# A change to a kernel

A Trainium2 kernel in raw Bass. Each change is traced through the code before it is run; then its result is given, and at the end why.

## The inputs

The reference program's inputs, by name, type and shape:

~~~text
x: float32 [64, 128, 384]
adj: int32 [64, 128, 128]
L0_gnn_W1: float32 [384, 384]
L0_gnn_b1: float32 [384]
L0_gnn_W2: float32 [384, 384]
L0_gnn_b2: float32 [384]
L0_gnn_W3: float32 [384, 384]
L0_gnn_b3: float32 [384]
L0_gnn_W4: float32 [384, 384]
L0_gnn_b4: float32 [384]
L0_ffn_weight_t: int8 [384, 384]
L0_ffn_bias: float32 [384]
~~~

## The kernel

This version passes the check below. Parts that the changes do not touch are left out, as marked.

~~~python
from contextlib import ExitStack
import concourse.bass as bass
from concourse import mybir
ALU = mybir.AluOpType
ACT = mybir.ActivationFunctionType
AX = mybir.AxisListType
F32 = mybir.dt.float32
F16 = mybir.dt.float16
BF16 = mybir.dt.bfloat16
I32 = mybir.dt.int32
U32 = mybir.dt.uint32
EPS = 1e-5
SCALE = 28.0
NEG = -1e9
KEEP = 3e38
ACT_SCALE = 0.02
EFF_SCALE = ACT_SCALE * 0.01
MAGIC = 1.5 * 2.0**23
XS = 16.0
PS = 4096.0
DIA, NOSELF, PRIOR = range(3)
BY_Y, BY_A, BY_V = range(3)
TINY = 1e-20
class Step:
    def __init__(self, eng, value, peeled):
        self.value = value
        self.peeled = peeled
        self.plus = {k: max(0, value + k) if peeled else value + k for k in (-2, -1, 0, 1, 2)}
        if not peeled:
            for k in self.plus:
                eng.compute_val(self.plus[k])
    def __add__(self, k):
        return self.plus[k]
    def __sub__(self, k):
        return self.plus[-k]
def build(nc, x, adj, W1, b1, W2, b2, W3, b3, W4, b4, Wq, bias, out):
    B, P, D = x.shape
    G = 4
    NG = B // G
    C = D // P
    Y2 = D + 1
    assert P == 128 and D % P == 0 and B % (2 * G) == 0 and D < 512
    with ExitStack() as ctx:
        def sb(name, shape, dt=F32):
            return ctx.enter_context(nc.sbuf_tensor(name, shape, dt))
        def sem(name):
            return ctx.enter_context(nc.semaphore(name))
        def sems(name, n):
            return [sem(f"{name}{i}") for i in range(n)]
        ps = ctx.enter_context(nc.psum_tensor("ps", [P, 8, 512], F32))
        ring_w = [ps[:, 4 + i, :] for i in range(4)]
        u_bank = [ps[:, i, :].bitcast(BF16) for i in (0, 1)]
        q_bank = [ps[:, i, :] for i in (2, 1, 3)]
        pt_bank = [ps[:, i, :] for i in (3, 0)]
        ft_bank = [ps[:, i, :].bitcast(F16) for i in (0, 2)]
        gt_bank = [ps[:, i, :] for i in (2, 1)]
        xt_bank = [ps[:, i, :] for i in (0, 1, 2)]
        s_bank = ps[:, 3, :]
        w_in = sb("w_in", [P, 4, C, D + 1])
        wq_in = sb("wq_in", [P, C, D // 4], I32)
        wq = sb("wq", [P, C, D], BF16)
        b9 = sb("b9", [3 * C, P])
        bcol = sb("bcol", [P, 3, C])
        brow = sb("brow", [P, 3, D])
        bwide = sb("bwide", [P, 2, C, P])
        w4t = sb("w4t", [P, C, D])
        a32 = sb("a32", [P, C, D + 1])
        c32 = sb("c32", [P, D + 1])
        c_col = sb("c_col", [P, C])
        c_diag = sb("c_diag", [P, C, P])
        b3w4 = sb("b3w4", [P, D])
        y32 = sb("y32", [P, C, 2 * D])
        a_hi = sb("a_hi", [P, C, D], F16)
        a_lo = sb("a_lo", [P, C, D], F16)
        yw_hi = sb("yw_hi", [P, C, 2 * D + 2], F16)
        yw_lo = sb("yw_lo", [P, C, 2 * D + 2], F16)
        ident = sb("ident", [P, P])
        ident16 = sb("ident16", [P, P], F16)
        identb = sb("identb", [P, P], BF16)
        wmax = sb("wmax", [P, 3 * C + 2])
        wmax_all = sb("wmax_all", [P, 3 * C + 2])
        top = sb("top", [P, 3])
        pow2 = sb("pow2", [P, 3])
# ... lines 84 to 87 left out
        c_s = sb("c_s", [P, C])
        k_att = sb("k_att", [P, 1])
        k_neg = sb("k_neg", [P, 1])
        neg_s = sb("neg_s", [P, 1])
        six_s = sb("six_s", [P, 1])
        k_out = sb("k_out", [P, 1])
        b34 = sb("b34", [P, D])
        mhalf = sb("mhalf", [P, G])
        x_t = sb("x_t", [P, 2, G, D])
        adj_t = sb("adj_t", [P, 2, G, P], I32)
        st1 = sb("st1", [P, G, 6])
        mv1 = sb("mv1", [P, G, 2])
        ve1 = sb("ve1", [P, G])
        rs1 = sb("rs1", [P, G])
        mr1 = sb("mr1", [P, G])
        nm1 = sb("nm1", [P, G])
        xn = sb("xn", [P, G, D])
        xb = sb("xb", [P, 2, G, D])
        xt_hi = sb("xt_hi", [P, 2, C, G * P], F16)
        xt_lo = sb("xt_lo", [P, 2, C, G * P], F16)
        q_hi = sb("q_hi", [P, C, G * P], F16)
        q_lo = sb("q_lo", [P, C, G * P], F16)
        y_hi = sb("y_hi", [P, 2, G, 2 * D + 2], F16)
        y_lo = sb("y_lo", [P, 2, G, 2 * D + 2], F16)
        keep0 = sb("keep0", [P, 2, G, P])
        keep1 = sb("keep1", [P, G, P])
        bound = sb("bound", [P, 2, G, P])
        masked = sb("masked", [P, 3, G, P])
        mx = sb("mx", [P, 2, G])
        mx_prior = sb("mx_prior", [P, G])
        rsum_hl = sb("rsum_hl", [P, G])
        r2 = sb("r2", [P, G])
        attmax = sb("attmax", [P, 2, G])
        ebias = sb("ebias", [P, 3, G])
        allm = sb("allm", [P, G])
        ex = sb("ex", [P, 3, G, P])
        esum = sb("esum", [P, 3, G])
        rsum = sb("rsum", [P, 3, G])
        rr = sb("rr", [P, G])
        u = sb("u", [P, G, P])
        fexp = sb("fexp", [P, G, P])
        f2 = sb("f2", [P, G, P])
        fsum = sb("fsum", [P, G])
        rf = sb("rf", [P, G])
        fn = sb("fn", [P, G, P])
        pn = sb("pn", [P, G, P])
        f_hl = sb("f_hl", [P, 2, G, P], F16)
        ft_hl = sb("ft_hl", [P, 2, G, P], F16)
        pt_hi = sb("pt_hi", [P, G * P], F16)
        pt_lo = sb("pt_lo", [P, G * P], F16)
        gt_hi = sb("gt_hi", [P, G * P], F16)
        gt_lo = sb("gt_lo", [P, G * P], F16)
        x1 = sb("x1", [P, 2, G, D])
        st2 = sb("st2", [P, G, 6])
        mv2 = sb("mv2", [P, G, 2])
        ve2 = sb("ve2", [P, G])
        rs2 = sb("rs2", [P, G])
# ... lines 145 to 148 left out
        flat_w = w_in[:].rearrange("p n c d -> p (n c d)")
        o_t = flat_w[:, 0:2 * G * D].rearrange("p (s g d) -> p s g d", s=2, g=G)
        v2 = flat_w[:, 2 * G * D:3 * G * D].rearrange("p (g d) -> p g d", g=G)
        w_loaded = sems("w_loaded", 2)
# ... lines 153 to 172 left out
        v_ready = sem("v_ready")
        scales_ready = sem("scales_ready")
        a_hi_ready = sem("a_hi_ready")
        a_ready = sem("a_ready")
        b34_ready = sem("b34_ready")
        x_loaded = sems("x_loaded", 2)
        adj_loaded = sems("adj_loaded", 2)
        stored = sems("stored", 2)
        st1_done, mv1_done, ve1_done, rs1_done, mr1_done, nm1_done = (
            sem(n) for n in ("st1_done", "mv1_done", "ve1_done", "rs1_done", "mr1_done", "nm1_done"))
        xn_done = sem("xn_done")
        xb_done = sem("xb_done")
        xt_ps = sems("xt_ps", C)
        xt_hi_done = sems("xt_hi_done", C)
        xt_lo_done = sems("xt_lo_done", C)
        y_ps = sems("y_ps", 2 * G)
        y_hi_done = sems("y_hi_done", 2 * G)
        y_lo_done = sems("y_lo_done", 2 * G)
        q_ps = sems("q_ps", C)
        q_hi_done = sems("q_hi_done", C)
        q_lo_done = sems("q_lo_done", C)
        s_ps = sem("s_ps")
        keep_done = sem("keep_done")
        bound_done = sem("bound_done")
        masked_done, mx_done, rhl_done, r2_done, attmax_done, ebias_done = (
            sem(n) for n in ("masked_done", "mx_done", "rhl_done", "r2_done", "attmax_done", "ebias_done"))
        scores_read = sem("scores_read")
        mx_prior_done = sem("mx_prior_done")
        pbias_done = sem("pbias_done")
        ex_done = sems("ex_done", 3)
        rsum_done = sem("rsum_done")
        rsum2_done = sem("rsum2_done")
        rr_done = sem("rr_done")
        u_done = sem("u_done")
        fexp_done = sem("fexp_done")
        f2_done = sem("f2_done")
        rf_done = sem("rf_done")
        fn_done = sem("fn_done")
        pn_done = sem("pn_done")
        f_hi_done = sem("f_hi_done")
        f_lo_done = sem("f_lo_done")
        pt_ps = sem("pt_ps")
        ft_ps = sem("ft_ps")
        pt_hi_done = sem("pt_hi_done")
        pt_lo_done = sem("pt_lo_done")
        ft_done = sem("ft_done")
        gt_ps = sem("gt_ps")
        gt_hi_done = sem("gt_hi_done")
        gt_lo_done = sem("gt_lo_done")
        o_ps = sems("o_ps", G)
# ... lines 223 to 232 left out
        z_ps = sems("z_ps", G)
        x1b_done = sem("x1b_done")
        out_done = sems("out_done", G)
        x_dram = x.rearrange("(k g) n d -> k n g d", g=G)
        adj_dram = adj.rearrange("(k g) n m -> k n g m", g=G)
        out_dram = out.rearrange("(k g) n d -> k n g d", g=G)
        def steps(eng, step):
            for t in range(4):
                step(Step(eng, t, True), t % 2, t >= 1, t >= 2)
            with eng.Fori(0, (NG - 6) // 2) as i:
                for half in (0, 1):
                    step(Step(eng, 2 * i + (4 + half), False), half, True, True)
            step(Step(eng, NG - 2, True), NG % 2, True, True)
        def last(eng):
            return [Step(eng, NG + k, True) for k in (-1, 0, 1)]
        def slot_count(t, half, ahead):
            odd = (half + ahead) % 2
            if t.peeled:
                return 16 * ((t.value + ahead - odd) // 2 + 1)
            return (t.value + (ahead - odd + 2)) * 8
        block = ctx.enter_context(nc.Block())
        @block.sync
        def _(sp):
            def load_x(t, half, ahead):
                g, slot = t.value + ahead, (half + ahead) % 2
                sp.dma_start(x_t[:, slot], x_dram[g] if isinstance(g, int) else
                             x_dram[bass.ds(g, 1)].rearrange("k n g d -> (k n) g d")
                             ).then_inc(x_loaded[slot], 16)
            def load_adj(t, half, ahead):
                g, slot = t.value + ahead, (half + ahead) % 2
                sp.dma_start(adj_t[:, slot], adj_dram[g] if isinstance(g, int) else
                             adj_dram[bass.ds(g, 1)].rearrange("k n g m -> (k n) g m")
                             ).then_inc(adj_loaded[slot], 16)
            def load(t, half, ahead):
                load_x(t, half, ahead)
                load_adj(t, half, ahead)
            def load_w(n, w):
                sp.dma_start(w_in[:, n, :, 0:D], w.rearrange("(c p) d -> p c d", p=P)
                             ).then_inc(w_loaded[n], 16)
# ... lines 272 to 279 left out
            for n, row in enumerate((b3, b4, bias)):
                sp.dma_start(brow[:, n, :], row.rearrange("(a d) -> a d", a=1).to_broadcast([P, D])
                             ).then_inc(b_loaded, 16)
            load(first, 0, 1)
            sp.dma_start(wq_in[:], Wq.rearrange("(c p) m -> p c m", p=P)).then_inc(wq_loaded, 16)
            def step(t, half, b, c):
                if not (t.peeled and t.value + 2 >= NG):
                    sp.wait_ge(xb_done, t + 1)
                    sp.wait_ge(keep_done, t + 1)
                    sp.wait_ge(masked_done, t + 1)
                    load(t, half, 2)
                if c:
# ... lines 292 to 294 left out
                    dst = out_dram[g] if isinstance(g, int) else \
                        out_dram[bass.ds(g, 1)].rearrange("k n g d -> (k n) g d")
                    sp.dma_start(dst, o_t[:, half]).then_inc(stored[half], 16)
            def finish():
                for g in (NG - 3, NG - 2):
                    for i in range(G):
                        sp.wait_ge(out_done[i], g + 1)
                    sp.dma_start(out_dram[g], o_t[:, g % 2]).then_inc(stored[g % 2], 16)
                for i in range(G):
                    sp.wait_ge(out_done[i], NG)
                    sp.dma_start(out_dram[NG - 1, :, i], o_t[:, 1, i]).then_inc(stored[1], 16)
                sp.wait_ge(stored[0], 16 * (NG // 2))
                sp.wait_ge(stored[1], 16 * (NG // 2 + G - 1))
# ... lines 308 to 310 left out
        def _(pe):
            def prep():
                bank = [0]
                def take():
                    i = bank[0]
                    if i >= 8:
                        pe.wait_ge(prep_sb, i - 7)
                    bank[0] += 1
                    return ps[:, i % 8, :]
                def summed(acc, width, stationary, moving):
                    for k in range(C):
                        mm = pe.matmul(acc[:, 0:width], stationary(k), moving(k),
                                       start=(k == 0), stop=(k == C - 1))
                    mm.then_inc(prep_pe, 1)
# ... lines 325 to 353 left out
            def product(acc, pairs, opens=True, closes=True):
                for n, (st, mv) in enumerate(pairs):
                    mm = pe.matmul(acc, st, mv, start=(opens and n == 0), stop=(closes and n == len(pairs) - 1))
                return mm
            def transpose_x(chunk):
                for i in range(G):
                    mm = pe.transpose(xt_bank[chunk][:, P * i:P * (i + 1)],
                                      xn[:, i, P * chunk:P * (chunk + 1)], ident[:])
                mm.then_inc(xt_ps[chunk], 1)
            def y_unit(half, n):
                i, second = divmod(n, 2)
                lo, hi = (D, D + Y2) if second else (0, D)
                cols, rows = slice(lo, hi), slice(P * i, P * (i + 1))
                pairs = []
                for k in range(C):
                    pairs += [(xt_hi[:, half, k, rows], yw_hi[:, k, cols]),
                              (xt_hi[:, half, k, rows], yw_lo[:, k, cols]),
                              (xt_lo[:, half, k, rows], yw_hi[:, k, cols])]
                product(ring_w[n % 4][:, 0:hi - lo], pairs).then_inc(y_ps[n], 1)
            def q_unit(half, j):
                cols = slice(P * j, P * (j + 1))
                pairs = []
                for k in range(C):
                    pairs += [(a_hi[:, k, cols], xt_hi[:, half, k, :]), (a_hi[:, k, cols], xt_lo[:, half, k, :]),
                              (a_lo[:, k, cols], xt_hi[:, half, k, :])]
                product(q_bank[j], pairs).then_inc(q_ps[j], 1)
            def z_unit(i):
                product(ring_w[i][:, 0:D], [(xqt[:, i, k, :], wq[:, k, :]) for k in range(C)]
                        ).then_inc(z_ps[i], 1)
            def o_pairs(half, i):
                rows = slice(P * i, P * (i + 1))
                ys = 1 - half
                one, two = slice(0, D), slice(D, 2 * D)
                return ([(ft_hl[:, 0, i, :], y_hi[:, ys, i, one]), (ft_hl[:, 0, i, :], y_lo[:, ys, i, one]),
                         (ft_hl[:, 1, i, :], y_hi[:, ys, i, one])],
                        [(gt_hi[:, rows], y_hi[:, ys, i, two]), (gt_hi[:, rows], y_lo[:, ys, i, two]),
                         (gt_lo[:, rows], y_hi[:, ys, i, two])])
            def o_unit(half, i):
                f_pairs, pf_pairs = o_pairs(half, i)
                product(ring_w[i][:, 0:D], f_pairs + pf_pairs).then_inc(o_ps[i], 1)
            def transposes_x(t, b):
                pe.wait_ge(xn_done, t + 2)
                pe.wait_ge(ft_done, t + 0)
                transpose_x(0)
                pe.wait_ge(q_lo_done[1], t + 1)
                transpose_x(1)
                if b:
                    pe.wait_ge(gt_lo_done, t + 0)
                else:
                    pe.wait_ge(q_lo_done[0], t + 1)
                transpose_x(2)
            def quantised_t(h):
                for i in range(2):
                    for k in range(C):
                        mm = pe.transpose(u_bank[h][:, P * (C * i + k):P * (C * i + k + 1)],
                                          xq[:, 2 * h + i, P * k:P * (k + 1)], identb[:])
                mm.then_inc(xqt_ps[h], 1)
            def p_t(t, late=0):
                pe.wait_ge(pn_done, t + 0)
                for i in range(G):
                    mm = pe.transpose(pt_bank[late][:, P * i:P * (i + 1)], pn[:, i, :], ident[:])
                mm.then_inc(pt_ps, 1)
            def f_t(t, late=0):
                pe.wait_ge(f_lo_done, t + 0)
                for h in range(2):
                    for i in range(G):
                        mm = pe.transpose(ft_bank[late][:, P * (G * h + i):P * (G * h + i + 1)],
                                          f_hl[:, h, i, :], ident16[:])
                mm.then_inc(ft_ps, 1)
            def pf_t(t, late=0):
                pe.wait_ge(pt_lo_done, t + 0)
                for i in range(G):
                    rows = slice(P * i, P * (i + 1))
                    mm = product(gt_bank[late][:, rows], [
                        (f_hl[:, 0, i, :], pt_hi[:, rows]), (f_hl[:, 0, i, :], pt_lo[:, rows]),
                        (f_hl[:, 1, i, :], pt_hi[:, rows])])
                mm.then_inc(gt_ps, 1)
            def scores(t, half):
                pe.wait_ge(q_lo_done[2], t + 1)
                for i in range(G):
                    rows = slice(P * i, P * (i + 1))
                    pairs = []
                    for k in range(C):
                        pairs += [(q_hi[:, k, rows], xt_hi[:, half, k, rows]),
                                  (q_hi[:, k, rows], xt_lo[:, half, k, rows]),
                                  (q_lo[:, k, rows], xt_hi[:, half, k, rows])]
                    mm = product(s_bank[:, rows], pairs)
                mm.then_inc(s_ps, 1)
# ... lines 442 to 468 left out
            def z_units(t, units):
                for n in units:
                    pe.wait_ge(xqt_done[n // 2], t - 1)
                    pe.wait_ge(y_lo_done[4 + n], t + 1)
                    z_unit(n)
            def o_units(t, half, c):
                pe.wait_ge(ft_done, t + 0)
                pe.wait_ge(gt_lo_done, t + 0)
                pe.wait_ge(y_lo_done[2 * G - 1], t + 0)
                for n in range(G):
                    if c:
                        pe.wait_ge(out_done[n], t - 1)
                    else:
                        pe.wait_ge(y_lo_done[4 + n], t + 1)
                    o_unit(half, n)
            def step(t, half, b, c):
# ... lines 485 to 489 left out
                if b:
                    pe.wait_ge(scores_read, t + 0)
                    p_t(t)
                    if c:
# ... lines 494 to 506 left out
            def finish():
# ... lines 508 to 510 left out
                q_unit(1, 1)
                pe.wait_ge(scores_read, t + 0)
                q_unit(1, 2)
                pe.wait_ge(xqt_done[0], t - 1)
# ... lines 515 to 557 left out
        def _(act):
# ... lines 559 to 561 left out
            def prep():
                n = [0]
                def copy(dst):
                    acc = ps[:, n[0] % 8, 0:dst.shape[-1]]
                    act.wait_ge(prep_pe, n[0] + 1)
                    n[0] += 1
                    nc.scalar.activation(dst, acc, ACT.Copy).then_inc(prep_sb, 1)
# ... lines 569 to 575 left out
                act.wait_ge(prep_pe, 2 * C + 1)
                nc.scalar.activation(w_in[:, 1, :, D], ps[:, 2 * C, C:2 * C], ACT.Copy)
                copy(bcol[:].rearrange("p n c -> p (n c)"))
                for i in range(C):
# ... lines 580 to 593 left out
                    wq_in[:].rearrange("p c d -> p (c d)").bitcast(mybir.dt.int8), ACT.Copy
                    ).then_inc(wq_ready, 1)
                act.wait_ge(scales_ready, 1)
                nc.scalar.activation(a_hi[:], a32[:, :, 0:D], ACT.Copy,
                                     scale=w_scale[:, BY_A:BY_A + 1]).then_inc(a_hi_ready, 1)
            def bounds(t, half):
                act.wait_ge(keep_done, t + 1)
                act.wait_ge(scores_read, t + 0)
                nc.scalar.activation(bound[:, 0], keep0[:, half], ACT.Identity, bias=neg_s[:], scale=KEEP)
                nc.scalar.activation(bound[:, 1], keep1[:], ACT.Identity, bias=neg_s[:],
                                     scale=KEEP).then_inc(bound_done, 1)
            def y_high(t, half, n):
                i, second = divmod(n, 2)
                lo, hi = (D, D + Y2) if second else (0, D)
                act.wait_ge(y_ps[n], t + 1)
                nc.scalar.activation(y_hi[:, half, i, lo:hi], ring_w[n % 4][:, 0:hi - lo],
                                     ACT.Copy).then_inc(y_hi_done[n], 1)
            def exps(t, kind):
                for i in range(G):
                    ins = nc.scalar.activation(ex[:, kind, i], masked[:, kind, i], ACT.Exp,
                                               bias=ebias[:, kind, i:i + 1], scale=k_att[:],
                                               accum_out=esum[:, kind, i:i + 1])
                ins.then_inc(ex_done[kind], 1)
            def exps_att(t, kind):
                act.wait_ge(ebias_done, t + 0)
                ex_used, esum_used = {DIA: (u_done, rsum2_done), NOSELF: (pn_done, rsum_done)}[kind]
                act.wait_ge(ex_used, t - 1)
                act.wait_ge(esum_used, t - 1)
                exps(t, kind)
            def xt_high(t, half):
                act.wait_ge(s_ps, t + 0)
                for k in range(C):
                    act.wait_ge(xt_ps[k], t + 2)
                    nc.scalar.activation(xt_hi[:, 1 - half, k, :], xt_bank[k], ACT.Copy
                                         ).then_inc(xt_hi_done[k], 1)
            def q_high(t, j):
                act.wait_ge(q_ps[j], t + 1)
                if j == 0:
                    act.wait_ge(s_ps, t + 0)
                nc.scalar.activation(q_hi[:, j, :], q_bank[j], ACT.Identity,
                                     bias=c_s[:, j:j + 1]).then_inc(q_hi_done[j], 1)
            def exp_fused(t):
                act.wait_ge(u_done, t + 0)
                act.wait_ge(rr_done, t + 0)
                act.wait_ge(f2_done, t - 1)
                for i in range(G):
                    ins = nc.scalar.activation(fexp[:, i], u[:, i], ACT.Exp, scale=rr[:, i:i + 1])
                ins.then_inc(fexp_done, 1)
            def exp_prior(t):
                act.wait_ge(pbias_done, t + 1)
                act.wait_ge(u_done, t + 0)
                act.wait_ge(rsum2_done, t + 0)
                exps(t, PRIOR)
            def norm50(half, graphs, closes=True):
                for i in graphs:
                    ins = nc.scalar.activation(v2[:, i], x1[:, half, i], ACT.Identity,
                                               bias=nm2[:, i:i + 1], scale=rs2[:, i:i + 1])
                if closes:
                    ins.then_inc(v2_done, 1)
            def quantised_sb(t):
                act.wait_ge(z_ps[G - 1], t - 2)
                for h in range(2):
                    act.wait_ge(xqt_ps[h], t - 1)
                    nc.scalar.activation(
                        xqt[:, 2 * h:2 * h + 2].rearrange("p g c m -> p (g c m)"),
                        u_bank[h][:, 0:2 * D], ACT.Copy).then_inc(xqt_done[h], 1)
            def f_high(t):
                act.wait_ge(fn_done, t + 0)
                act.wait_ge(gt_ps, t - 1)
                act.wait_ge(ft_ps, t - 1)
                nc.scalar.activation(f_hl[:, 0], fn[:], ACT.Copy, scale=PS).then_inc(f_hi_done, 1)
            def p_t_high(t, late=0):
                act.wait_ge(pt_ps, t + 0)
                nc.scalar.activation(pt_hi[:], pt_bank[late], ACT.Copy, scale=PS).then_inc(pt_hi_done, 1)
            def f_t_sb(t, late=0):
                act.wait_ge(ft_ps, t + 0)
                act.wait_ge(o_ps[G - 1], t - 1)
                nc.scalar.activation(ft_hl[:].rearrange("p h g m -> p (h g m)"),
                                     ft_bank[late], ACT.Copy).then_inc(ft_done, 1)
            def pf_t_high(t, late=0):
                act.wait_ge(gt_ps, t + 0)
                nc.scalar.activation(gt_hi[:], gt_bank[late], ACT.Copy, scale=1.0 / PS
                                     ).then_inc(gt_hi_done, 1)
            def to_q0(t, half, b, c):
# ... lines 678 to 685 left out
                if b:
                    exps_att(t, DIA)
                y_high(t, half, 3)
                y_high(t, half, 4)
                if b:
                    exps_att(t, NOSELF)
                y_high(t, half, 5)
                if b:
# ... lines 694 to 702 left out
            def step(t, half, b, c):
                to_q0(t, half, b, c)
                if b:
                    p_t_high(t)
                    f_t_sb(t)
                q_high(t, 1)
                if b:
                    pf_t_high(t)
                q_high(t, 2)
                xt_high(t, half)
                exp_prior(t)
# ... lines 714 to 743 left out
        def _(dve):
            chained = [0]
            def chain(ins):
                chained[0] += 1
                ins.then_inc(prep_chain, 1)
                dve.wait_ge(prep_chain, chained[0])
            def stats1(t, half, ahead, i):
                if i == 0:
                    dve.wait_ge(nm1_done, t + ahead)
                    dve.wait_ge(x_loaded[(half + ahead) % 2], slot_count(t, half, ahead))
                ins = nc.vector.bn_stats(st1[:, i], x_t[:, (half + ahead) % 2, i])
                if i == G - 1:
                    ins.then_inc(st1_done, 1)
            def means1(t, ahead):
                dve.wait_ge(ident_ready, 1)
                dve.wait_ge(st1_done, t + (ahead + 1))
                for i in range(G):
                    ins = nc.vector.bn_aggr(mv1[:, i], st1[:, i])
                ins.then_inc(mv1_done, 1)
            def keeps(t, half):
                dve.wait_ge(adj_loaded[half], slot_count(t, half, 0))
                dve.wait_ge(bound_done, t + 0)
                nc.vector.tensor_scalar(keep0[:, half], adj_t[:, half], 0.0, None, ALU.not_equal)
                nc.vector.tensor_scalar(keep1[:], adj_t[:, half], 1.0, None, ALU.not_equal
                                        ).then_inc(keep_done, 1)
            def prep():
                chain(nc.vector.memset(mhalf[:], -0.5))
                def greatest(n, src):
                    return nc.vector.tensor_reduce(wmax[:, n:n + 1], src, AX.X, ALU.max,
                                                   apply_absolute_value=True)
# ... lines 774 to 777 left out
                for n, src in enumerate((0, 2)):
                    nc.vector.tensor_copy(bwide[:, n], bcol[:, src].rearrange("p (c o) -> p c o", o=1)
                                          .to_broadcast([P, C, P])).then_inc(bwide_ready, 1)
                first = Step(dve, 0, True)
                for i in range(G):
                    stats1(first, 0, 0, i)
                means1(first, 0)
                for i in range(C):
                    dve.wait_ge(prep_sb, 2 + 2 * C + i)
                    ins = greatest(C + i, y32[:, i, D:2 * D])
                ins.then_inc(y_max_ready, 1)
                def scales(lo, hi):
                    chain(nc.vector.tensor_scalar(top[:, lo:hi], top[:, lo:hi], TINY, None, ALU.max))
                    chain(nc.vector.tensor_scalar(pow2[:, lo:hi].bitcast(U32), top[:, lo:hi].bitcast(U32),
                                                  0x7F800000, None, ALU.bitwise_and))
                    chain(nc.vector.reciprocal(rpow2[:, lo:hi], pow2[:, lo:hi]))
                    return nc.vector.tensor_scalar(w_scale[:, lo:hi], rpow2[:, lo:hi], 4.0, None, ALU.mult)
                dve.wait_ge(y_max_shared, 1)
                chain(nc.vector.tensor_reduce(top[:, BY_Y:BY_Y + 1], wmax_all[:, 0:2 * C], AX.X, ALU.max))
                scales(BY_Y, BY_Y + 1).then_inc(y_scale_ready, 1)
                for i in range(C):
                    dve.wait_ge(yw_hi_ready, i + 1)
                    ins = nc.vector.scalar_tensor_tensor(
                        yw_lo[:, i, 0:2 * D], y32[:, i], w_scale[:, BY_Y:BY_Y + 1], yw_hi[:, i, 0:2 * D],
                        ALU.mult, ALU.subtract)
                ins.then_inc(yw_ready, 1)
                for i in range(C):
                    dve.wait_ge(prep_sb, 2 + 3 * C + i)
# ... lines 806 to 811 left out
                nc.vector.tensor_copy(top[:, BY_V:BY_V + 1], wmax_all[:, 3 * C + 1:3 * C + 2])
                chain(nc.vector.tensor_reduce(top[:, BY_A:BY_A + 1], wmax_all[:, 2 * C:3 * C + 1], AX.X,
                                              ALU.max))
                chain(scales(BY_A, BY_V + 1))
                pow_a, rpow_a = pow2[:, BY_A:BY_A + 1], rpow2[:, BY_A:BY_A + 1]
                scale_a, scale_v = w_scale[:, BY_A:BY_A + 1], w_scale[:, BY_V:BY_V + 1]
                chain(nc.vector.tensor_scalar(yw_hi[:, :, 2 * D], a32[:, :, D], scale_v, None, ALU.mult))
                nc.vector.scalar_tensor_tensor(yw_lo[:, :, 2 * D], a32[:, :, D], scale_v,
                                               yw_hi[:, :, 2 * D], ALU.mult, ALU.subtract
                                               ).then_inc(v_ready, 1)
                chain(nc.vector.tensor_tensor(c_diag[:], c32[:, 0:D].rearrange("p (c m) -> p c m", c=C),
                                              ident[:].rearrange("p (o m) -> p o m", o=1)
                                              .to_broadcast([P, C, P]), ALU.mult))
                chain(nc.vector.tensor_reduce(c_col[:], c_diag[:], AX.X, ALU.add))
                units = SCALE * XS * XS * 4.0
                nc.vector.tensor_scalar(r_k[:], pow2[:, BY_V:BY_V + 1], XS / units, None, ALU.mult)
                nc.vector.tensor_scalar(k_att[:], pow_a, 1.0 / units, None, ALU.mult)
                nc.vector.tensor_scalar(k_neg[:], pow_a, -1.0 / units, None, ALU.mult)
                nc.vector.tensor_scalar(neg_s[:], rpow_a, NEG * units, None, ALU.mult)
                nc.vector.tensor_scalar(six_s[:], rpow_a, 6.0 * units, None, ALU.mult)
                nc.vector.tensor_scalar(k_out[:], pow2[:, BY_Y:BY_Y + 1], 1.0 / (4.0 * XS * PS), None, ALU.mult)
# ... lines 833 to 836 left out
                dve.wait_ge(b_loaded, 16 * 3)
                chain(nc.vector.tensor_tensor(b34[:], b3w4[:], brow[:, 0, :], ALU.add))
                nc.vector.tensor_tensor(b34[:], b34[:], brow[:, 1, :], ALU.add).then_inc(b34_ready, 1)
                dve.wait_ge(scales_ready, 1)
            def a_low():
                dve.wait_ge(a_hi_ready, 1)
                nc.vector.scalar_tensor_tensor(a_lo[:], a32[:, :, 0:D], w_scale[:, BY_A:BY_A + 1], a_hi[:],
                                               ALU.mult, ALU.subtract).then_inc(a_ready, 1)
            def y_low(t, half, n):
                i, second = divmod(n, 2)
                lo, hi = (D, D + Y2) if second else (0, D)
                dve.wait_ge(y_hi_done[n], t + 1)
                nc.vector.tensor_tensor(y_lo[:, half, i, lo:hi], ring_w[n % 4][:, 0:hi - lo],
                                        y_hi[:, half, i, lo:hi], ALU.subtract).then_inc(y_lo_done[n], 1)
            def final(t, half, n):
                dve.wait_ge(z_ps[n], t - 1)
                nc.vector.scalar_tensor_tensor(o_t[:, half, n], ring_w[n][:, 0:D], EFF_SCALE,
                                               o_t[:, half, n], ALU.mult, ALU.add).then_inc(out_done[n], 1)
            def x1_rows(t, half, n):
                dve.wait_ge(o_ps[n], t + 0)
                nc.vector.scalar_tensor_tensor(x1[:, 1 - half, n], ring_w[n][:, 0:D], k_out[:],
                                               xb[:, 1 - half, n], ALU.mult, ALU.add).then_inc(x1_done[n], 1)
            def row_stats(t, prev, n, closes=False):
                dve.wait_ge(x1_done[n], t + 0)
                ins = nc.vector.bn_stats(st2[:, n], x1[:, prev, n])
                if closes:
                    ins.then_inc(st2_done, 1)
            def q_low(t, j):
                dve.wait_ge(q_hi_done[j], t + 1)
                nc.vector.scalar_tensor_tensor(q_lo[:, j, :], q_bank[j], c_s[:, j:j + 1],
                                               q_hi[:, j, :], ALU.add, ALU.subtract).then_inc(q_lo_done[j], 1)
            def xt_low(t, half):
                for k in range(C):
                    dve.wait_ge(xt_hi_done[k], t + 2)
                    nc.vector.tensor_tensor(xt_lo[:, 1 - half, k, :], xt_bank[k],
                                            xt_hi[:, 1 - half, k, :], ALU.subtract
                                            ).then_inc(xt_lo_done[k], 1)
            def row_terms(t, prev):
                dve.wait_ge(ebias_done, t - 1)
                nc.vector.tensor_tensor(rsum_hl[:], y_hi[:, prev, :, 2 * D], y_lo[:, prev, :, 2 * D],
                                        ALU.add).then_inc(rhl_done, 1)
                dve.wait_ge(rhl_done, t + 0)
                nc.vector.scalar_tensor_tensor(r2[:], rsum_hl[:], r_k[:], beta_s[:].to_broadcast([P, G]),
                                               ALU.mult, ALU.add).then_inc(r2_done, 1)
            def masked_scores(t, prev, between=None):
                row_terms(t, prev)
                dve.wait_ge(s_ps, t + 0)
                dve.wait_ge(ex_done[DIA], t - 1)
                dve.wait_ge(ex_done[NOSELF], t - 1)
                sc = s_bank.rearrange("p (g m) -> p g m", g=G)
                nc.vector.tensor_tensor(masked[:, DIA], sc, bound[:, 0], ALU.min)
                nc.vector.tensor_tensor(masked[:, NOSELF], sc, bound[:, 1], ALU.min
                                        ).then_inc(scores_read, 1)
                if between:
                    between()
                dve.wait_ge(scores_read, t + 0)
                nc.vector.tensor_reduce(mx[:], masked[:, DIA:NOSELF + 1], AX.X, ALU.max).then_inc(mx_done, 1)
                dve.wait_ge(r2_done, t + 0)
                dve.wait_ge(mx_done, t + 0)
                r2_twice = r2[:].rearrange("p (o g) -> p o g", o=1).to_broadcast([P, 2, G])
                nc.vector.scalar_tensor_tensor(attmax[:], mx[:], k_att[:], r2_twice, ALU.mult, ALU.add
                                               ).then_inc(attmax_done, 1)
                dve.wait_ge(attmax_done, t + 0)
                nc.vector.tensor_tensor(ebias[:, DIA:NOSELF + 1], r2_twice, attmax[:], ALU.subtract
                                        ).then_inc(ebias_done, 1)
            def prior(t, half):
                dve.wait_ge(bound_done, t + 1)
                dve.wait_ge(ex_done[PRIOR], t + 0)
                nc.vector.scalar_tensor_tensor(masked[:, PRIOR], adj_t[:, half], six_s[:], bound[:, 0],
                                               ALU.mult, ALU.min).then_inc(masked_done, 1)
                dve.wait_ge(masked_done, t + 1)
                nc.vector.tensor_reduce(mx_prior[:], masked[:, PRIOR], AX.X, ALU.max
                                        ).then_inc(mx_prior_done, 1)
                dve.wait_ge(mx_prior_done, t + 1)
                nc.vector.tensor_tensor(allm[:], mx_prior[:], neg_s[:].to_broadcast([P, G]), ALU.is_le)
                nc.vector.tensor_tensor(ebias[:, PRIOR], mx_prior[:], k_neg[:].to_broadcast([P, G]), ALU.mult
                                        ).then_inc(pbias_done, 1)
            def clip(graphs):
                lo, hi = graphs
                nc.vector.tensor_scalar(v2[:, lo:hi], v2[:, lo:hi], 127.0, -128.0, ALU.min, ALU.max
                                        ).then_inc(vc_done, 1)
            def quantise(graphs):
                lo, hi = graphs
                nc.vector.tensor_scalar(xq[:, lo:hi], v2[:, lo:hi], MAGIC, -MAGIC, ALU.add, ALU.add
                                        ).then_inc(xq_done, 1)
            def sums_dia_prior(t):
                dve.wait_ge(ex_done[DIA], t + 0)
                dve.wait_ge(ex_done[PRIOR], t + 0)
                dve.wait_ge(fexp_done, t - 1)
                nc.vector.reciprocal(rsum[:, DIA], esum[:, DIA])
                nc.vector.reciprocal(rsum[:, PRIOR], esum[:, PRIOR]).then_inc(rsum2_done, 1)
            def sums_product(t):
                dve.wait_ge(rsum2_done, t + 0)
                nc.vector.tensor_tensor(rr[:], rsum[:, DIA], rsum[:, PRIOR], ALU.mult).then_inc(rr_done, 1)
            def sums_noself(t):
                dve.wait_ge(ex_done[NOSELF], t + 0)
                dve.wait_ge(pn_done, t - 1)
                nc.vector.reciprocal(rsum[:, NOSELF], esum[:, NOSELF]).then_inc(rsum_done, 1)
            def fusion(t, prev):
                dve.wait_ge(fexp_done, t + 0)
                dve.wait_ge(fn_done, t - 1)
                for i in range(G):
                    ins = nc.vector.scalar_tensor_tensor(f2[:, i], keep0[:, prev, i], allm[:, i:i + 1],
                                                         fexp[:, i], ALU.max, ALU.mult,
                                                         accum_out=fsum[:, i:i + 1])
                ins.then_inc(f2_done, 1)
                dve.wait_ge(f2_done, t + 0)
                nc.vector.reciprocal(rf[:], fsum[:]).then_inc(rf_done, 1)
            def f_low(t):
                dve.wait_ge(f_hi_done, t + 0)
                nc.vector.scalar_tensor_tensor(f_hl[:, 1], fn[:], PS, f_hl[:, 0], ALU.mult,
                                               ALU.subtract).then_inc(f_lo_done, 1)
            def p_t_low(t, late=0):
                dve.wait_ge(pt_hi_done, t + 0)
                nc.vector.scalar_tensor_tensor(pt_lo[:], pt_bank[late], PS, pt_hi[:], ALU.mult,
                                               ALU.subtract).then_inc(pt_lo_done, 1)
            def pf_t_low(t, late=0):
                dve.wait_ge(gt_hi_done, t + 0)
                nc.vector.scalar_tensor_tensor(gt_lo[:], gt_bank[late], 1.0 / PS, gt_hi[:], ALU.mult,
                                               ALU.subtract).then_inc(gt_lo_done, 1)
            def means2(count, graphs):
                dve.wait_ge(ident_ready, 1)
                dve.wait_ge(st2_done, count)
                for i in graphs:
                    ins = nc.vector.bn_aggr(mv2[:, i], st2[:, i])
                ins.then_inc(mv2_done, 1)
            def to_q0(t, half, b, c, ahead):
                prev = 1 - half
# ... lines 965 to 1005 left out
            def step(t, half, b, c):
                prev = 1 - half
                to_q0(t, half, b, c, True)
                if c:
                    dve.wait_ge(x1b_done, t - 1)
                    final(t, half, 0)
                    final(t, half, 1)
# ... lines 1013 to 1023 left out
                if b:
                    dve.wait_ge(xb_done, t + 0)
                    dve.wait_ge(ve2_done, t - 1)
                    dve.wait_ge(mr2_done, t - 1)
# ... lines 1028 to 1036 left out
            def finish():
# ... lines 1038 to 1042 left out
                p_t_low(t, 1)
                dve.wait_ge(x1b_done, t - 1)
                masked_scores(t1, 1, lambda: pf_t_low(t, 1))
                dve.wait_ge(xb_done, t + 0)
                dve.wait_ge(ve2_done, t - 1)
                dve.wait_ge(mr2_done, t - 1)
# ... lines 1049 to 1067 left out
                pf_t_low(t1, 1)
                dve.wait_ge(xb_done, t1 + 0)
                dve.wait_ge(ve2_done, t1 - 1)
                dve.wait_ge(mr2_done, t1 - 1)
# ... lines 1072 to 1086 left out
                for h in range(2):
# ... lines 1088 to 1091 left out
                    quantise((2 * h, 2 * h + 2))
                    dve.wait_ge(x1b_done, t1 - 1)
                    final(t1, 0, 2 * h)
                    final(t1, 0, 2 * h + 1)
                for n in range(G):
                    dve.wait_ge(x1b_done, t2 - 1 + n // 2)
                    final(t2, 1, n)
            prep()
            steps(dve, step)
            finish()
        @block.gpsimd
        def _(pool):
            nc.gpsimd.memset(ident[:], 0.0).then_inc(ident_zero, 1)
            pool.wait_ge(ident_zero, 1)
            nc.gpsimd.affine_select(out=ident[:], in_=ident[:], compare_op=ALU.not_equal, fill=1.0, base=0,
                                    pattern=[[-1, P]], channel_multiplier=1).then_inc(ident_ready, 1)
            def norm_coefficients(mv, ve, rs, mr, nm, mv_done, ve_done, rs_done, mr_done, nm_done, scale,
                                  count, graphs=(0, G)):
                cols = slice(*graphs)
                pool.wait_ge(ident_ready, 1)
                pool.wait_ge(mv_done, count)
                nc.gpsimd.tensor_scalar(ve[:, cols], mv[:, cols, 1], scale**-2, EPS * scale**-2, ALU.mult, ALU.add
                                        ).then_inc(ve_done, 1)
                pool.wait_ge(ve_done, count)
                nc.gpsimd.tensor_tensor(rs[:, cols], ve[:, cols], mhalf[:, cols], ALU.pow).then_inc(rs_done, 1)
                pool.wait_ge(rs_done, count)
                nc.gpsimd.tensor_tensor(mr[:, cols], mv[:, cols, 0], rs[:, cols], ALU.mult).then_inc(mr_done, 1)
                pool.wait_ge(ident_ready, 1)
                pool.wait_ge(mr_done, count)
                nc.gpsimd.tensor_scalar(nm[:, cols], mr[:, cols], -1.0, 0.0, ALU.mult, ALU.add).then_inc(nm_done, 1)
            def coefficients1(t, ahead):
                norm_coefficients(mv1, ve1, rs1, mr1, nm1, mv1_done, ve1_done, rs1_done, mr1_done, nm1_done, XS,
                                  t + (ahead + 1))
            def normalise(t, half, ahead):
                pool.wait_ge(ident_ready, 1)
                pool.wait_ge(nm1_done, t + (ahead + 1))
                for k in range(C):
                    pool.wait_ge(xt_ps[k], t + ahead)
                for i in range(G):
                    ins = nc.gpsimd.tensor_scalar(xn[:, i], x_t[:, (half + ahead) % 2, i], rs1[:, i:i + 1],
                                                  nm1[:, i:i + 1], ALU.mult, ALU.add)
                ins.then_inc(xn_done, 1)
            def coefficients2(t, count, graphs):
                pool.wait_ge(ident_ready, 1)
                pool.wait_ge(v2_done, t - 2)
                norm_coefficients(mv2, ve2, rs2, mr2, nm2, mv2_done, ve2_done, rs2_done, mr2_done, nm2_done,
                                  1.0 / ACT_SCALE, count, graphs)
            def x1_bias(half, graphs):
                lo, hi = graphs
                nc.gpsimd.tensor_tensor(
                    o_t[:, half, lo:hi], x1[:, half, lo:hi], brow[:, 2, :].rearrange("p (o d) -> p o d", o=1)
                    .to_broadcast([P, hi - lo, D]), ALU.add).then_inc(x1b_done, 1)
            def exps_product(t):
                pool.wait_ge(ex_done[DIA], t + 0)
                pool.wait_ge(ex_done[PRIOR], t + 0)
                pool.wait_ge(fexp_done, t - 1)
                nc.gpsimd.tensor_tensor(u[:], ex[:, DIA], ex[:, PRIOR], ALU.mult).then_inc(u_done, 1)
            def p_norm(t):
                pool.wait_ge(rsum_done, t + 0)
                pool.wait_ge(pt_ps, t - 1)
                nc.gpsimd.tensor_tensor(pn[:], ex[:, NOSELF], rsum[:, NOSELF].rearrange("p (g o) -> p g o", o=1)
                                        .to_broadcast([P, G, P]), ALU.mult).then_inc(pn_done, 1)
            def f_norm(t):
                pool.wait_ge(rf_done, t + 0)
                pool.wait_ge(f_lo_done, t - 1)
                nc.gpsimd.tensor_tensor(fn[:], f2[:], rf[:].rearrange("p (g o) -> p g o", o=1)
                                        .to_broadcast([P, G, P]), ALU.mult).then_inc(fn_done, 1)
            def x_bias(t, half):
                for n in range(G):
                    pool.wait_ge(x1_done[n], t - 1)
                nc.gpsimd.tensor_tensor(
                    xb[:, half], x_t[:, half], b34[:].rearrange("p (o d) -> p o d", o=1)
                    .to_broadcast([P, G, D]), ALU.add).then_inc(xb_done, 1)
            def to_f(t, half, b, c):
                if c:
                    coefficients2(t, t - 1, (0, G))
                    if not (t.peeled and t.value < 4):
                        pool.wait_ge(stored[half], slot_count(t, half, -4))
                    x1_bias(half, (0, G))
                if b:
                    exps_product(t)
                    p_norm(t)
                    f_norm(t)
            def step(t, half, b, c):
                to_f(t, half, b, c)
                coefficients1(t, 1)
                normalise(t, half, 1)
                x_bias(t, half)
            def finish():
                t, t1, t2 = last(pool)
                to_f(t, 1, True, True)
                x_bias(t, 1)
                exps_product(t1)
                p_norm(t1)
                coefficients2(t1, t1 - 1, (0, G))
                f_norm(t1)
                pool.wait_ge(stored[0], slot_count(t1, 0, -4))
# ... lines 1189 to 1196 left out
            pool.wait_ge(y_max_ready, 1)
            nc.gpsimd.partition_all_reduce(wmax_all[:, 0:2 * C], wmax[:, 0:2 * C], P,
                                           bass.bass_isa.ReduceOp.max).then_inc(y_max_shared, 1)
            normalise(Step(pool, 0, True), 0, 0)
            pool.wait_ge(a_max_ready, 1)
            nc.gpsimd.partition_all_reduce(wmax_all[:, 2 * C:], wmax[:, 2 * C:], P,
                                           bass.bass_isa.ReduceOp.max).then_inc(a_max_shared, 1)
            pool.wait_ge(b34_ready, 1)
            steps(pool, step)
            finish()
_INS = ['x', 'adj', 'L0_gnn_W1', 'L0_gnn_b1', 'L0_gnn_W2', 'L0_gnn_b2', 'L0_gnn_W3', 'L0_gnn_b3',
        'L0_gnn_W4', 'L0_gnn_b4', 'L0_ffn_weight_t', 'L0_ffn_bias']
def kernel(**inputs):
# ... lines 1210 to 1214 left out
    for name in _INS:
# ... lines 1216 to 1219 left out
        args.append(nc.dram_tensor(name, a.shape, mybir.dt.from_np(a.dtype), kind="ExternalInput").ap())
    args.append(nc.dram_tensor("out", arrays["x"].shape, F32, kind="ExternalOutput").ap())
# ... lines 1222 to 1225 left out
~~~

## The check

Each version is built for the chip and then run in the instruction-level simulator with its race detector on. The run must end, and the outputs must be finite and agree with the reference within bounds. A version can fail by a data race, a semaphore race, a deadlock, NaN or inf, wrong values, a read of memory that it has not written, or a refusal by the build. The simulator fills memory that was never written with NaN and refuses most reads of bytes that still belong to an earlier tile.

## Change 1, to the kernel above

~~~diff
--- before.py
+++ after.py
@@ -56,6 +56,8 @@
         gt_bank = [ps[:, i, :] for i in (2, 1)]
         xt_bank = [ps[:, i, :] for i in (0, 1, 2)]
         s_bank = ps[:, 3, :]
+        mx = s_bank[:, 0:2 * G].rearrange("p (k g) -> p k g", k=2)
+        attmax = s_bank[:, 2 * G:4 * G].rearrange("p (k g) -> p k g", k=2)
         w_in = sb("w_in", [P, 4, C, D + 1])
         wq_in = sb("wq_in", [P, C, D // 4], I32)
         wq = sb("wq", [P, C, D], BF16)
@@ -113,11 +115,9 @@
         keep1 = sb("keep1", [P, G, P])
         bound = sb("bound", [P, 2, G, P])
         masked = sb("masked", [P, 3, G, P])
-        mx = sb("mx", [P, 2, G])
         mx_prior = sb("mx_prior", [P, G])
         rsum_hl = sb("rsum_hl", [P, G])
         r2 = sb("r2", [P, G])
-        attmax = sb("attmax", [P, 2, G])
         ebias = sb("ebias", [P, 3, G])
         allm = sb("allm", [P, G])
         ex = sb("ex", [P, 3, G, P])
@@ -194,8 +194,9 @@
         s_ps = sem("s_ps")
         keep_done = sem("keep_done")
         bound_done = sem("bound_done")
-        masked_done, mx_done, rhl_done, r2_done, attmax_done, ebias_done = (
-            sem(n) for n in ("masked_done", "mx_done", "rhl_done", "r2_done", "attmax_done", "ebias_done"))
+        masked_done, mx_done, rhl_done, r2_done, attmax_done = (
+            sem(n) for n in ("masked_done", "mx_done", "rhl_done", "r2_done", "attmax_done"))
+        both_masked = sem("both_masked")
         scores_read = sem("scores_read")
         mx_prior_done = sem("mx_prior_done")
         pbias_done = sem("pbias_done")
@@ -615,7 +616,7 @@
                                                accum_out=esum[:, kind, i:i + 1])
                 ins.then_inc(ex_done[kind], 1)
             def exps_att(t, kind):
-                act.wait_ge(ebias_done, t + 0)
+                act.wait_ge(scores_read, t + 0)
                 ex_used, esum_used = {DIA: (u_done, rsum2_done), NOSELF: (pn_done, rsum_done)}[kind]
                 act.wait_ge(ex_used, t - 1)
                 act.wait_ge(esum_used, t - 1)
@@ -872,7 +873,7 @@
                                             xt_hi[:, 1 - half, k, :], ALU.subtract
                                             ).then_inc(xt_lo_done[k], 1)
             def row_terms(t, prev):
-                dve.wait_ge(ebias_done, t - 1)
+                dve.wait_ge(scores_read, t - 1)
                 nc.vector.tensor_tensor(rsum_hl[:], y_hi[:, prev, :, 2 * D], y_lo[:, prev, :, 2 * D],
                                         ALU.add).then_inc(rhl_done, 1)
                 dve.wait_ge(rhl_done, t + 0)
@@ -886,19 +887,19 @@
                 sc = s_bank.rearrange("p (g m) -> p g m", g=G)
                 nc.vector.tensor_tensor(masked[:, DIA], sc, bound[:, 0], ALU.min)
                 nc.vector.tensor_tensor(masked[:, NOSELF], sc, bound[:, 1], ALU.min
-                                        ).then_inc(scores_read, 1)
+                                        ).then_inc(both_masked, 1)
                 if between:
                     between()
-                dve.wait_ge(scores_read, t + 0)
-                nc.vector.tensor_reduce(mx[:], masked[:, DIA:NOSELF + 1], AX.X, ALU.max).then_inc(mx_done, 1)
+                dve.wait_ge(both_masked, t + 0)
+                nc.vector.tensor_reduce(mx, masked[:, DIA:NOSELF + 1], AX.X, ALU.max).then_inc(mx_done, 1)
                 dve.wait_ge(r2_done, t + 0)
                 dve.wait_ge(mx_done, t + 0)
                 r2_twice = r2[:].rearrange("p (o g) -> p o g", o=1).to_broadcast([P, 2, G])
-                nc.vector.scalar_tensor_tensor(attmax[:], mx[:], k_att[:], r2_twice, ALU.mult, ALU.add
+                nc.vector.scalar_tensor_tensor(attmax, mx, k_att[:], r2_twice, ALU.mult, ALU.add
                                                ).then_inc(attmax_done, 1)
                 dve.wait_ge(attmax_done, t + 0)
-                nc.vector.tensor_tensor(ebias[:, DIA:NOSELF + 1], r2_twice, attmax[:], ALU.subtract
-                                        ).then_inc(ebias_done, 1)
+                nc.vector.tensor_tensor(ebias[:, DIA:NOSELF + 1], r2_twice, attmax, ALU.subtract
+                                        ).then_inc(scores_read, 1)
             def prior(t, half):
                 dve.wait_ge(bound_done, t + 1)
                 dve.wait_ge(ex_done[PRIOR], t + 0)
@@ -1137,15 +1138,16 @@
                 norm_coefficients(mv2, ve2, rs2, mr2, nm2, mv2_done, ve2_done, rs2_done, mr2_done, nm2_done,
                                   1.0 / ACT_SCALE, count, graphs)
             def x1_bias(half, graphs):
-                lo, hi = graphs
-                nc.gpsimd.tensor_tensor(
-                    o_t[:, half, lo:hi], x1[:, half, lo:hi], brow[:, 2, :].rearrange("p (o d) -> p o d", o=1)
-                    .to_broadcast([P, hi - lo, D]), ALU.add).then_inc(x1b_done, 1)
+                for i in range(*graphs):
+                    ins = nc.gpsimd.tensor_tensor(o_t[:, half, i], x1[:, half, i], brow[:, 2, :], ALU.add)
+                ins.then_inc(x1b_done, 1)
             def exps_product(t):
                 pool.wait_ge(ex_done[DIA], t + 0)
                 pool.wait_ge(ex_done[PRIOR], t + 0)
                 pool.wait_ge(fexp_done, t - 1)
-                nc.gpsimd.tensor_tensor(u[:], ex[:, DIA], ex[:, PRIOR], ALU.mult).then_inc(u_done, 1)
+                for i in range(G):
+                    ins = nc.gpsimd.tensor_tensor(u[:, i], ex[:, DIA, i], ex[:, PRIOR, i], ALU.mult)
+                ins.then_inc(u_done, 1)
             def p_norm(t):
                 pool.wait_ge(rsum_done, t + 0)
                 pool.wait_ge(pt_ps, t - 1)
@@ -1159,9 +1161,9 @@
             def x_bias(t, half):
                 for n in range(G):
                     pool.wait_ge(x1_done[n], t - 1)
-                nc.gpsimd.tensor_tensor(
-                    xb[:, half], x_t[:, half], b34[:].rearrange("p (o d) -> p o d", o=1)
-                    .to_broadcast([P, G, D]), ALU.add).then_inc(xb_done, 1)
+                for i in range(G):
+                    ins = nc.gpsimd.tensor_tensor(xb[:, half, i], x_t[:, half, i], b34[:], ALU.add)
+                ins.then_inc(xb_done, 1)
             def to_f(t, half, b, c):
                 if c:
                     coefficients2(t, t - 1, (0, G))
~~~

### Trace

1. The hunks in the diff's order.
 - `mx` and `attmax` become views of `s_bank`: columns 0:8 and 8:16 of PSUM bank 3, each shaped [128, 2, 4].
 - Their two SBUF tensors go.
 - `ebias_done` goes and `both_masked` arrives.
 - `exps_att` and `row_terms` wait on `scores_read`, with unchanged counts.
 - In `masked_scores` the second `min` increments `both_masked`, and `scores_read` moves to the `ebias` subtraction. The reduce waits on `both_masked`.
 - `x1_bias`, `exps_product` and `x_bias` on GpSimd become loops over the graphs, incrementing on the last instruction.

2. Shapes and operand rules. `s_bank` is [128, 512] fp32, so `s_bank[:, 0:8]` rearranged with k=2 is [128, 2, 4] in bytes 0–31, and `attmax` sits in bytes 32–63. `masked[:, DIA:NOSELF + 1]` is [128, 2, 4, 128]; reducing X gives [128, 2, 4], which matches. All three small instructions run on the Vector engine. The Trainium skill's PSUM page allows 4-byte writes from it and at most one tensor input from PSUM. Does any instruction take two? `scalar_tensor_tensor(attmax, mx, k_att[:], r2_twice, ...)` has `mx` in PSUM and `r2_twice` in SBUF. `tensor_tensor(ebias..., r2_twice, attmax, ...)` likewise has one. The output and input of the first are disjoint bytes. These forms are legal.

3. Does writing `mx` destroy scores still needed? Columns 0:16 belong to graph 0's scores. The readers are the two `min` instructions; the second carries `.then_inc(both_masked, 1)`, and the Vector queue is strict FIFO. The reduce follows `dve.wait_ge(both_masked, t + 0)`. For t = 1 the first increment takes it to 1; t = 2 needs 2; the final `masked_scores(t1)` needs NG. No other instruction reads the scores afterwards, since both masked copies are in SBUF. The scores are dead by then.

4. The chain through the small values: reduce writes `mx` and increments `mx_done`; the wait on `mx_done` t precedes its read. The next writes `attmax` with `attmax_done`; that wait precedes the subtraction. Every byte of both views is written under these names before its read, in every trip, so neither stale scores nor unwritten PSUM is read.

5. Who else touches bank 3? After `prep`, `ps` index 3 serves `q_bank[2]`, `pt_bank[0]` and `s_bank`. Neither `u_bank` (0, 1), `ft_bank` (0, 2), `gt_bank` (2, 1), `xt_bank` (0, 1, 2) nor `ring_w` (4–7) reaches it. Can TensorE write bank 3 while the Vector engine uses the two views? In a step with `b`, PE runs `pe.wait_ge(scores_read, t + 0)` and then `p_t(t)`, whose target is `pt_bank[0]`. The t-th `scores_read` increment now rides on the `ebias` subtraction, the last access to `attmax`. At t = 1 PE waits for 1, at t = 2 for 2, and at a middle t the same. The name moved with the increment. At t = 0 there is no `masked_scores`.

6. The rest of bank 3's cycle. In the step, `q_bank[2]` needs q of the current group; its ACT read follows `q_ps[2]`, and `scores(t, half)` waits `q_lo_done[2]` at t + 1. In finish the printed order is `q_unit(1, 1)`, `pe.wait_ge(scores_read, t + 0)`, `q_unit(1, 2)`, with t = NG - 1: again after the subtraction of that trip. The position of `q_unit(half, 2)` in step is in left-out lines. Its bank was also the target of `p_t(t)`, which the printed wait guards.

7. The last use: `masked_scores(t1, 1, ...)` works on bank 3 until `scores_read` reaches NG. A later `p_t(t1)` waits `pn_done` NG, which needs `rsum_done` NG, which needs `ex_done[NOSELF]` NG, which follows `act.wait_ge(scores_read, t + 0)` with NG in `exps_att`. Whichever bank it takes, it is behind the subtraction. The ACT reads of bank 3 come after PE increments (`pt_ps`, `q_ps[2]`), so no bank collision arises there. A Vector write ignores the written-bits, and `scores` opens each product with `start` on n == 0, so it overwrites the small values.

8. Moved meanings of `scores_read`. `exps_att` needs `masked` and `ebias`: the subtraction comes after both. `bounds` overwrites `bound` after `scores_read` t, now later than before, still after both `min` reads. `row_terms` waits `scores_read` t - 1, and the (t - 1)-th increment is by the last reader of `r2`, so its overwrite is protected; `rsum_hl` was read by the instruction behind `r2_done`. `ebias` is overwritten only after `ex_done[DIA]` and `ex_done[NOSELF]` at t - 1. All increments come from one instruction per trip on one engine, so no wait can be met by a different one.

9. Does the later increment close a cycle? With `between` absent, the new delay contains only Vector work plus `r2_done`, which `row_terms` has already issued. In finish, `between` is `pf_t_low(t, 1)`, needing `gt_hi_done` at NG - 1, while `scores_read` NG is withheld. That value needs `pf_t(t, late=1)` on PE into bank 1, after `pt_lo_done` NG - 1; `p_t_low(t, 1)` is issued before `masked_scores(t1)`. `pf_t` and `pf_t_high` do not wait on `scores_read`, and the late banks avoid bank 3. `exps_att(t1)` formerly waited `ebias_done`, already behind `between`, so it gains no new edge. `bounds` only waits up to NG - 1 for an existing group. The finish bodies of PE and ACT, and the `masked_scores` call in `to_q0` with any `between`, are left out. No printed line makes a cycle, but this is the place with the least printed evidence.

10. `x1_bias` loop: for `(0, G)` i runs 0, 1, 2, 3; each operand is [128, D] in SBUF, `brow[:, 2, :]` included. Is one increment on i = 3 enough for all four? The skill's TensorE page gives per-Q7 strict FIFO, and the GPSIMD page completes an instruction only when all eight cores' writes have drained. A core finishing i = 3 has finished its share of 0–2. `x1b_done` still rises by one per call, so `final`'s counts hold. The `stored` wait stays ahead of the first write.

11. `exps_product`: i = 0..3, each [128, 128]; the three waits stand before the loop, and `u_done` comes with i = 3. No loop instruction reads another's output, so the stale cross-core read the page warns of cannot occur. `x_bias`: `x_t[:, half, i]` and `b34[:]` are both [128, D]; the `x1_done` waits precede all four writes, and `b34_ready` precedes `steps`. `xb_done` still gates the reload of `x_t` after the last read.

12. Space and names: SBUF shrinks, and the semaphore total is unchanged. Printed uses of `ebias_done` are all replaced.

13. Weighing: no printed line fails. The riskiest new access is the Vector write of `mx` and `attmax` into bank 3 against PE's `p_t`; `pe.wait_ge(scores_read, t + 0)` with the moved increment closes it. The remaining doubt is a wait cycle through unprinted calls. The forecast is that the version passes.

Verdict before the run: it passes the check (chance of passing: 84 in 100).

### Result

The version passed the check. It also gave the right result on a Trainium2 chip.

## Why change 1 passed

A near version failed with a data race:

~~~text
PsumBankConflict: PSUM bank conflict (core 0): DVE WRITE(ps) and the earlier PE WRITE(ps) both use PSUM bank 4, partitions 0-31, and nothing orders them: the earlier instruction is PE instruction #211 and engine DVE is only synchronized with PE instructions through #202.
Prior Instruction I-449 :  PE Matmult out=[dt.float32@ps_set+2048:[[4096, 128], [1, 384]]] in=[dt.float16@yw_hi_set+1540:[[2310, 128], [1, 384]], dt.float16@xt_lo_set+2560:[[3072, 128], [1, 128]]] start_tensor_calc=False stop_tensor_calc=True tile_size=(128, 128) tile_position=(0, 0)  update:S[y_ps0]++1
[cut]
~~~

From that version to this one (the hunks that bear on the fault; 2 others are left out):

~~~diff
--- before.py
+++ after.py
@@ -57,8 +57,6 @@
         xt_bank = [ps[:, i, :] for i in (0, 1, 2)]
         s_bank = ps[:, 3, :]
-        spare = ps[:, 4, 400:512]
-        mx = spare[:, 0:2 * G].rearrange("p (k g) -> p k g", k=2)
-        attmax = spare[:, 2 * G:4 * G].rearrange("p (k g) -> p k g", k=2)
-        mx_prior = spare[:, 4 * G:5 * G]
+        mx = s_bank[:, 0:2 * G].rearrange("p (k g) -> p k g", k=2)
+        attmax = s_bank[:, 2 * G:4 * G].rearrange("p (k g) -> p k g", k=2)
         w_in = sb("w_in", [P, 4, C, D + 1])
         wq_in = sb("wq_in", [P, C, D // 4], I32)
@@ -118,4 +116,5 @@
         bound = sb("bound", [P, 2, G, P])
         masked = sb("masked", [P, 3, G, P])
+        mx_prior = sb("mx_prior", [P, G])
         rsum_hl = sb("rsum_hl", [P, G])
         r2 = sb("r2", [P, G])
@@ -196,6 +195,7 @@
         keep_done = sem("keep_done")
         bound_done = sem("bound_done")
-        masked_done, mx_done, rhl_done, r2_done, attmax_done, ebias_done = (
-            sem(n) for n in ("masked_done", "mx_done", "rhl_done", "r2_done", "attmax_done", "ebias_done"))
+        masked_done, mx_done, rhl_done, r2_done, attmax_done = (
+            sem(n) for n in ("masked_done", "mx_done", "rhl_done", "r2_done", "attmax_done"))
+        both_masked = sem("both_masked")
         scores_read = sem("scores_read")
         mx_prior_done = sem("mx_prior_done")
@@ -888,8 +888,8 @@
                 nc.vector.tensor_tensor(masked[:, DIA], sc, bound[:, 0], ALU.min)
                 nc.vector.tensor_tensor(masked[:, NOSELF], sc, bound[:, 1], ALU.min
-                                        ).then_inc(scores_read, 1)
+                                        ).then_inc(both_masked, 1)
                 if between:
                     between()
-                dve.wait_ge(scores_read, t + 0)
+                dve.wait_ge(both_masked, t + 0)
                 nc.vector.tensor_reduce(mx, masked[:, DIA:NOSELF + 1], AX.X, ALU.max).then_inc(mx_done, 1)
                 dve.wait_ge(r2_done, t + 0)
@@ -900,5 +900,5 @@
                 dve.wait_ge(attmax_done, t + 0)
                 nc.vector.tensor_tensor(ebias[:, DIA:NOSELF + 1], r2_twice, attmax, ALU.subtract
-                                        ).then_inc(ebias_done, 1)
+                                        ).then_inc(scores_read, 1)
             def prior(t, half):
                 dve.wait_ge(bound_done, t + 1)
@@ -907,9 +907,9 @@
                                                ALU.mult, ALU.min).then_inc(masked_done, 1)
                 dve.wait_ge(masked_done, t + 1)
-                nc.vector.tensor_reduce(mx_prior, masked[:, PRIOR], AX.X, ALU.max
+                nc.vector.tensor_reduce(mx_prior[:], masked[:, PRIOR], AX.X, ALU.max
                                         ).then_inc(mx_prior_done, 1)
                 dve.wait_ge(mx_prior_done, t + 1)
-                nc.vector.tensor_tensor(allm[:], mx_prior, neg_s[:].to_broadcast([P, G]), ALU.is_le)
-                nc.vector.tensor_tensor(ebias[:, PRIOR], mx_prior, k_neg[:].to_broadcast([P, G]), ALU.mult
+                nc.vector.tensor_tensor(allm[:], mx_prior[:], neg_s[:].to_broadcast([P, G]), ALU.is_le)
+                nc.vector.tensor_tensor(ebias[:, PRIOR], mx_prior[:], k_neg[:].to_broadcast([P, G]), ALU.mult
                                         ).then_inc(pbias_done, 1)
             def clip(graphs):
~~~

The risky point is PSUM bank 3. The Vector engine now writes `mx` and `attmax` there, and PE later writes `pt_bank[0]` in the same bank.

Before those writes, `dve.wait_ge(s_ps, t + 0)` puts PE's score products first, and `both_masked` puts both `min` reads before the reduce. After them, PE's `pe.wait_ge(scores_read, t + 0)` stands before `p_t(t)`, and in `finish` before `q_unit(1, 2)`. The `scores_read` increment moved to the `ebias` subtraction, the last reader of `attmax`. So that existing wait now covers the views.

The near version put `mx`, `attmax` and `mx_prior` in `ps[:, 4, 400:512]`. Bank 4 is also `ring_w[0]`. The message names a PE product of 384 columns there that updates `y_ps0`, and a Vector write with nothing ordering the two. Columns 400 and up miss those 384, but the skill's PSUM page counts a collision by bank and quadrant, not by address, and the checker does too. None of the three values' own waits names `y_ps`, and the message shows DVE synchronized with PE only through #202, before the product #211. Which of them made the Vector write is not named; `mx` or `mx_prior`, the first written of their chains, is likely.

This version moves two views to bank 3 and `mx_prior` to SBUF.

The trace in hindsight. The forecast was right. Step 5 decided it, with steps 3 and 8: the increment moved with the name `scores_read`, so PE's existing wait covers the last use of `attmax`. 

Recounted: `mx` takes columns 0:8 and `attmax` 8:16, bytes 0–31 and 32–63; the late banks are 0, 2 and 1; one semaphore leaves and one arrives.

Steps 5, 6 and 9 rest partly on left-out lines: the `masked_scores` call in `to_q0`, the place of `q_unit(half, 2)` in `step`, and the finish bodies. The pass settles their doubts about a wait cycle and about bank 3 for the checked run. The correct chip run fits this but does not prove every order there.

To carry over. When small values move into a PSUM bank that PE also writes, check that the wait before PE's next write to that bank is met only after the last access to those values; disjoint columns do not help, since collisions go by bank and quadrant.
